# A change to a kernel

A Trainium2 kernel in Tile. Each change is traced through the code before it is run; then its result is given, and at the end why.

## The reference

~~~python
import numpy as np
import jax
import jax.numpy as jnp
def _softmax(x, axis=-1):
    return jax.nn.softmax(x, axis=axis)
def _gelu(x):
    return jax.nn.gelu(x, approximate=True)
def _silu(x):
    return jax.nn.silu(x)
def _sigmoid(x):
    return jax.nn.sigmoid(x)
def _layernorm(x, axis=-1, eps=1e-05):
    m = jnp.mean(x, axis=axis, keepdims=True)
    v = jnp.var(x, axis=axis, keepdims=True)
    return (x - m) / jnp.sqrt(v + eps)
def _scatter_add(tgt, idx, src, axis=0):
    return tgt.at[idx].add(src)
def _segment_sum(src, seg, n):
    return jax.ops.segment_sum(src, seg, n)
kernel_name = 'mk_recurrent_d1_jaxref_r8_4b7ec9'
def setup_inputs(seed: int=0):
    np.random.seed(seed)
    _w = jnp.asarray
    def _L0_attn_setup():
        import jax, jax.numpy as jnp
        import numpy as np
        import math
        B, L, D, H = (32, 64, 512, 32)
        HD = D // H
        key = jax.random.key(seed)
        ks = jax.random.split(key, 9)
        s = 1.0 / math.sqrt(D)
        return {'x': jax.random.normal(ks[0], (B, L, D), jnp.float32), 'Wq': jax.random.normal(ks[1], (D, D), jnp.float32) * s, 'bq': jax.random.normal(ks[2], (D,), jnp.float32) * s, 'Wk': jax.random.normal(ks[3], (D, D), jnp.float32) * s, 'bk': jax.random.normal(ks[4], (D,), jnp.float32) * s, 'Wv': jax.random.normal(ks[5], (D, D), jnp.float32) * s, 'bv': jax.random.normal(ks[6], (D,), jnp.float32) * s, 'Wo': jax.random.normal(ks[7], (D, D), jnp.float32) * s, 'bo': jax.random.normal(ks[8], (D,), jnp.float32) * s}
    _L0_attn_in = _L0_attn_setup()
    def _L0_ffn_setup():
        import jax, jax.numpy as jnp
        import numpy as np
        BATCH, TOK, DIM, OUT = (4, 256, 512, 512)
        E, R, TOP_K = (8, 16, 2)
        SCALING = 16.0 / R
        key = jax.random.key(seed)
        ks = jax.random.split(key, 6)
        return {'x': jax.random.normal(ks[0], (BATCH, TOK, DIM), dtype=jnp.float32), 'W_base': jax.random.normal(ks[1], (OUT, DIM), dtype=jnp.float32) / np.sqrt(DIM), 'b_base': jax.random.normal(ks[2], (OUT,), dtype=jnp.float32) * 0.01, 'W_gate': jax.random.normal(ks[3], (E, DIM), dtype=jnp.float32) * 0.01, 'A': jax.random.normal(ks[4], (E, R, DIM), dtype=jnp.float32) / np.sqrt(DIM), 'B': jax.random.normal(ks[5], (OUT, OUT // OUT * R * 0 + R), dtype=jnp.float32)[None].repeat(E, 0) * 0.0 + jax.random.normal(ks[5], (E, OUT, R), dtype=jnp.float32) * 0.02}
    _L0_ffn_in = _L0_ffn_setup()
    _d = {'L0_attn_x': _L0_attn_in['x'], 'L0_attn_Wq': _L0_attn_in['Wq'], 'L0_attn_bq': _L0_attn_in['bq'], 'L0_attn_Wk': _L0_attn_in['Wk'], 'L0_attn_bk': _L0_attn_in['bk'], 'L0_attn_Wv': _L0_attn_in['Wv'], 'L0_attn_bv': _L0_attn_in['bv'], 'L0_attn_Wo': _L0_attn_in['Wo'], 'L0_attn_bo': _L0_attn_in['bo'], 'L0_ffn_W_base': _L0_ffn_in['W_base'], 'L0_ffn_b_base': _L0_ffn_in['b_base'], 'L0_ffn_W_gate': _L0_ffn_in['W_gate'], 'L0_ffn_A': _L0_ffn_in['A'], 'L0_ffn_B': _L0_ffn_in['B']}
    _x0 = _d['L0_attn_x']
    _d['L0_attn_x'] = jax.random.normal(jax.random.fold_in(jax.random.key(seed), 1), (2, 1024, 512), dtype=_x0.dtype)
    del _x0
    return _d
def reference(L0_attn_x, L0_attn_Wq, L0_attn_bq, L0_attn_Wk, L0_attn_bk, L0_attn_Wv, L0_attn_bv, L0_attn_Wo, L0_attn_bo, L0_ffn_W_base, L0_ffn_b_base, L0_ffn_W_gate, L0_ffn_A, L0_ffn_B):
    def _L0_attn_ref(x, Wq, bq, Wk, bk, Wv, bv, Wo, bo):
        import jax, jax.numpy as jnp
        import numpy as np
        import math
        B, L, D, H = (32, 64, 512, 32)
        HD = D // H
        b, l, d = x.shape
        h, hd = (H, HD)
        q = (x @ Wq.T + bq).reshape(b, l, h, hd).transpose(0, 2, 1, 3)
        k = (x @ Wk.T + bk).reshape(b, l, h, hd).transpose(0, 2, 1, 3)
        v = (x @ Wv.T + bv).reshape(b, l, h, hd).transpose(0, 2, 1, 3)
        scores = jnp.einsum('bhqd,bhkd->bhqk', q, k) / math.sqrt(hd)
        causal = jnp.tril(jnp.ones((l, l), bool))
        scores = jnp.where(causal, scores, -jnp.inf)
        att = jax.nn.softmax(scores, axis=-1)
        out = jnp.einsum('bhqk,bhkd->bhqd', att, v)
        out = out.transpose(0, 2, 1, 3).reshape(b, l, d)
        return out @ Wo.T + bo
    def _L0_ffn_ref(x, W_base, b_base, W_gate, A, B):
        import jax, jax.numpy as jnp
        import numpy as np
        BATCH, TOK, DIM, OUT = (4, 256, 512, 512)
        E, R, TOP_K = (8, 16, 2)
        SCALING = 16.0 / R
        result = jnp.einsum('bnd,od->bno', x, W_base) + b_base
        logits = jnp.einsum('bnd,ed->bne', x, W_gate)
        probs = jax.nn.softmax(logits.astype(jnp.float32), axis=-1)
        top_p, top_i = jax.lax.top_k(probs, TOP_K)
        top_p = top_p / jnp.sum(top_p, axis=-1, keepdims=True)
        top_p = top_p.astype(x.dtype)
        route_w = jnp.sum(jax.nn.one_hot(top_i, E, dtype=x.dtype) * top_p[..., None], axis=-2)
        h = jnp.einsum('bnd,erd->bner', x, A)
        hw = h * route_w[..., None]
        delta = jnp.einsum('bner,eor->bno', hw, B)
        return result + delta * SCALING
    x = L0_attn_x
    xn = _layernorm(x, axis=-1)
    s = _L0_attn_ref(xn, L0_attn_Wq, L0_attn_bq, L0_attn_Wk, L0_attn_bk, L0_attn_Wv, L0_attn_bv, L0_attn_Wo, L0_attn_bo)
    g = _silu(_L0_ffn_ref(xn, L0_ffn_W_base, L0_ffn_b_base, L0_ffn_W_gate, L0_ffn_A, L0_ffn_B))
    x = x + s * g
    return x
~~~

## The kernel

This version passes the check below. Parts that the changes do not touch are left out, as marked.

~~~python
from contextlib import ExitStack
import concourse.bass as bass
import concourse.tile as tile
from concourse import mybir
from concourse.masks import make_identity
from concourse._compat import with_exitstack
F32 = mybir.dt.float32
F32R = mybir.dt.float32r
BF16 = mybir.dt.bfloat16
I32 = mybir.dt.int32
AF = mybir.ActivationFunctionType
ALU = mybir.AluOpType
# ... lines 13 to 15 left out
P = 128
D = 512
H = 32
HD = 16
HP = 32
VS = HD + 1
VW = H * VS + HP - VS
NG = H // 4
KC = D // P
E = 8
R = 16
ER = E * R
LN_EPS = 1e-5
NEG = -3.0e38
NF = 2 + 4 * 2 * 4
# ... lines 31 to 38 stand in the diff
            for a in (*args, *named.values()):
                if hasattr(a, "shape"):
                    n = 1
# ... lines 42 to 48 stand in the diff
def attn_gated_block(ctx: ExitStack, tc: tile.TileContext, *args):
# ... lines 50 to 57 left out
            general(general_ctx, tc, *args)
# ... lines 59 to 64 stand in the diff
    TT = C // P
    ctx.enter_context(tc.manual_schedule(engines=ENGINES))
    cst = ctx.enter_context(tc.tile_pool(name="cst", bufs=1))
    sb = ctx.enter_context(tc.tile_pool(name="sb", bufs=2))
    small = ctx.enter_context(tc.tile_pool(name="small", bufs=3))
    ps_s = ctx.enter_context(tc.tile_pool(name="ps_s", bufs=2, space=PSUM))
    dram = ctx.enter_context(tc.tile_pool(name="dram", bufs=2, space=bass.MemoryType.DRAM))
    ps_mm = ctx.enter_context(tc.tile_pool(name="ps_mm", bufs=2, space=PSUM))
    ps_av = ctx.enter_context(tc.tile_pool(name="ps_av", bufs=2, space=PSUM))
    def chunk_tile(b, c):
        return sb.tile([P, TT, D], F32, tag="x", bufs=1, name=f"x_{b}_{c}")
# ... lines 76 to 87 left out
    def pair_up(t):
# ... lines 89 to 95 stand in the diff
    def load_whole(src, name):
        t = sb.tile([P, KC, D], F32, tag="xnT", bufs=3, name=name)
# ... lines 98 to 103 left out
    b_rows = sb.tile([2 * KC, P], F32, tag="hl", bufs=1, name="b_rows")
    nc.scalar.dma_start(out=b_rows[0:KC], in_=bq.rearrange("(kc p) -> kc p", p=P))
    nc.scalar.dma_start(out=b_rows[KC : 2 * KC], in_=bk.rearrange("(kc p) -> kc p", p=P))
    wqks = [load_qk(0)]
# ... lines 108 to 132 left out
    b_sb = cst.tile([P, 2 * KC], F32, name="b_sb")
    bq_sb, bk_sb = b_sb[:, 0:KC], b_sb[:, KC : 2 * KC]
    b_less = cst.tile([P, KC], F32, name="b_less")
    b_pair = cst.tile([P, 2 * KC], F32, name="b_pair")
# ... lines 137 to 140 left out
    for par in range(2):
        ve.tensor_reduce(
            half[:, par : par + 1],
            ident.rearrange("p (s a d) -> p a s d", a=2, d=HD)[:, par],
# ... lines 145 to 156 stand in the diff
        allow_small_or_imprecise_dtypes=True,
    )
    ones = cst.tile([P, 1], F32, name="ones")
    nc.gpsimd.memset(ones, 1.0)
    W = C // HD
    dens = cst.tile([P, NB * KC * NC - 1, W], F32, name="dens")
    rc_last = cst.tile([P, 2, TT, 4], F32, name="rc_last")
    MM = 0.853
    WAIT = object()
    PAUSE = object()
    turned_at, now = {}, [0]
    xns, xnTs, kTs, qTs, vs, gs, oTs, kfs = {}, {}, {}, {}, {}, {}, {}, []
# ... lines 169 to 199 left out
    SQ = 32
    NS = P // SQ
    def layernorm_task(b, c):
# ... lines 203 to 212 left out
        for _ in range(3 if b else 2):
# ... lines 214 to 220 left out
        xnT = sb.tile([P, KC, C], F32, tag="xnT", bufs=3, name=f"xnT_{b}_{c}")
        for k0 in range(0, KC, 2):
            sq = sb.tile([P, 2, NS, TT, SQ], F32, tag="sq", bufs=1, name="sq")
            for t in range(TT):
                yield PAUSE
                ve.transpose(
                    out=sq[:, :, :, t],
                    in_=tiles[t][:, k0 * P : (k0 + 2) * P].rearrange(
                        "p (k q d) -> p k q d", k=2, q=NS
# ... lines 230 to 239 stand in the diff
                        out=xnT[q * SQ : (q + 1) * SQ, k0 : k0 + 2].rearrange(
                            "d k (i m) -> d k i m", i=NS
# ... lines 242 to 252 stand in the diff
        kT = sb.tile([P, C], F32, tag="kf", bufs=2, name="kf_0_0_0")
        xnTs[0, 0], qTs[0, 0, 0] = xnT, qT
        kfs.append(kT)
        pq = ps_av.tile([P, C], F32, tag="av", name="pq_first")
        pk = ps_av.tile([P, C], F32, tag="av", name="pk_first")
        def turn(t):
            pt = mm_tile("pt_x")
            for k in range(KC):
# ... lines 261 to 267 stand in the diff
        def project_first(ps, w, t):
            cols = slice(t * P, (t + 1) * P)
# ... lines 270 to 273 left out
        def queries(par):
            ve.tensor_scalar(
                qT[:, par], pq, bq_sb[:, 0:1], half[:, par : par + 1], ALU.add, ALU.mult
# ... lines 277 to 283 stand in the diff
        s0 = yield from statistics(first[0 : 1])
        s1 = yield from statistics(first[1 : 2])
# ... lines 286 to 292 stand in the diff
        s3 = yield from statistics(first[3 : 4])
        transform(2, s2)
        project_first(pk, wqks[0][:, 3 * KC :], 0)
# ... lines 296 to 310 left out
        kTs[0, 0, 0] = sb.tile([P, 2, C], F32R, tag="kT", bufs=4, name="kT_0_0_0")
        low = sb.tile([P, C], F32, tag="rb", bufs=1, name="low_0_0_0")
        def apart():
            ve.stream_shuffle(low, kT, PAIRED)
# ... lines 315 to 326 stand in the diff
                pq, lhsT=wqks[oc][:, k, :], rhs=xnT[:, k, :], start=k == 0, stop=k == KC - 1
# ... lines 328 to 380 stand in the diff
            matmul(
                ps,
                lhsT=xnT[:, k, t * P : (t + 1) * P],
# ... lines 384 to 397 left out
    def v_task(b, i):
        if not first_v:
            first_v.append(value_tile(b, 0))
        pv = mm_tile("pv")
        for _ in project(pv, b, i, wv_sb):
            yield MM
        ve.tensor_add(
            heads(first_v[0])[:, i, :, 0:HD],
            pv.rearrange("p (h r) -> p h r", h=H),
            bv_sb.rearrange("p (h r) -> p h r", h=H),
        )
        vs[b, i] = first_v[0][:, i]
        yield MM
    BK = C // 2
# ... lines 412 to 442 left out
    def combine_task(name, given=None):
        src, bias = weights[name]
        w = given or load_whole(src, f"w_{name}")
        for _ in range(0 if given else 3):
            yield WAIT
        at = {
            (i, j): w[:, 2 * i : 2 * i + 2, BK * j : BK * j + BK]
            for i in range(2) for j in range(2)
# ... lines 451 to 458 stand in the diff
    def issue_parts():
# ... lines 460 to 475 left out
    def qk_weights_task(n):
        oc = n % KC
# ... lines 478 to 480 left out
        else:
            if n >= 2:
# ... lines 483 to 486 left out
                yield WAIT
            w = wqks[n]
            yield from four_sums(
                {(i, j): w[:, 4 * j + 2 * i : 4 * j + 2 * i + 2] for i in range(2) for j in range(2)},
# ... lines 491 to 496 stand in the diff
        qk_ready[n] = now[0] + (2 if n >= KC else 0)
        yield WAIT
# ... lines 499 to 508 left out
        def place(n):
            s[n] = sb.tile([P, 2, BK], F32, tag=f"sum{n}", bufs=1, name=f"asum{n}")
            return s[n]
# ... lines 512 to 528 left out
    def block_task(k, slot, final, more=None):
        name, b, c = stages[k]
        at = tokens(k)
        bias = weights[name][1]
# ... lines 533 to 603 left out
    def qk_blocks_task(k):
# ... lines 605 to 611 stand in the diff
        place = {"11": 0, "21": 2, "12": 4, "22": 6, "t1": 8, "t2": 10, "t3": 12, "t4": 14}
        def product(name, a):
            ps = mm_tile(name)[:, 0:BK]
            n = place[PARTS[made[k]]]
# ... lines 616 to 619 left out
        def add(o, ps, t, more=0.0):
# ... lines 621 to 632 left out
        add(keys[0], p5, keys[0])
        add(keys[1], p5, q[1])
        yield MM
# ... lines 636 to 642 stand in the diff
    def values_task(k):
        _, b, c = stages[k]
# ... lines 645 to 650 left out
    def block_of(t):
# ... lines 652 to 658 stand in the diff
                matmul(
                    ps[:, t * BK : t * BK + BK],
                    lhsT=hwTs[b, c][:, :, 2 * i + t],
                    rhs=wB_sb[:, BK * j : BK * j + BK],
# ... lines 663 to 665 left out
        def final(i, j):
            for x in [x for x in later if x[1].__name__ == "multiply"]:
# ... lines 668 to 686 stand in the diff
        def load():
# ... lines 688 to 695 stand in the diff
                if len(xts) < 4:
                    load()
            later.append((now[0] + 1, store))
# ... lines 699 to 701 left out
    g_tiles = {}
    def routed_task(b, c):
        hl = hls.pop((b, c))
# ... lines 705 to 709 left out
        def over(t):
            return t.unsqueeze(2).to_broadcast([P, TT, E])
        mx = each("mx")
        ve.tensor_reduce(mx, lg, AX.X, ALU.max)
# ... lines 714 to 720 stand in the diff
            key = every(f"key{n}")
            ve.tensor_tensor(key, p, over(m), ALU.is_equal)
            ve.tensor_tensor(
                key, key, rev.unsqueeze(1).to_broadcast([P, TT, E]), ALU.mult
# ... lines 725 to 747 left out
        sq = sb.tile([P, NS, TT, SQ], F32, tag="sq", bufs=1, name="hsq")
        ve.transpose(
# ... lines 750 to 769 stand in the diff
        hl = sb.tile([P, TT, ER + E], F32, tag="hl", bufs=1, name="hl")
        for t in range(TT):
# ... lines 772 to 778 stand in the diff
    def outputs(b, c):
        if (b, c) not in oTs:
            oTs[b, c] = sb.tile([P, KC, C], F32, tag="oT", name=f"oT_{b}_{c}")
        return oTs[b, c]
    def post(n, b, oc, c, avs):
# ... lines 784 to 788 left out
        back = dram.tile([2, 4, C], F32, tag="back", name="back")
        def leave():
            for par, t in enumerate((o, avs)):
                nc.sync.dma_start(
                    out=den[par].rearrange("s j w -> s (j w)"), in_=t[HD - par :: HP]
# ... lines 794 to 805 stand in the diff
            for par in range(2):
                nc.sync.dma_start(out=avs[HD - par :: HP], in_=back[par])
        def finish():
            rb = sb.tile([P, C], F32, tag="rb", bufs=1, name="rb")
# ... lines 810 to 829 stand in the diff
            ve.reciprocal(rc[:, a], pt2[:, a, :, HD - a])
# ... lines 831 to 839 left out
    turns, turned, posts, posted, later, patient, last_out = [], [], {}, [], [], [], []
# ... lines 841 to 848 left out
# ... lines 849 to 857 stand in the diff
            out=xt, in_=x[b, c * C : (c + 1) * C].rearrange("(t p) d -> p t d", p=P)
        )
        for t in range(TT):
            bases[t] = xt[:, t]
# ... lines 862 to 885 left out
        for _ in project_out(po, b, c, t, 0, KC):
# ... lines 887 to 891 left out
        for _ in project_out(po, b, c, t, 0, KC - 1):
# ... lines 893 to 931 left out
        steps = []
        for par in range(2):
# ... lines 934 to 941 left out
        steps = []
        for par in range(2):
# ... lines 944 to 951 left out
    units = [(b, oc, c) for b in range(NB) for oc in range(KC) for c in range(NC)]
    for n in range(1, 2 * KC * NB, 4):
        units[n], units[n + 1] = units[n + 1], units[n]
    plan, starts = [], {}
    for u in units:
# ... lines 957 to 963 stand in the diff
            self.due, self.steps, self.cost, self.after = due, steps, cost, after
            self.takes, self.frees, self.uses = dict(takes), dict(frees), uses
            self.ready = ready or (lambda: True)
            self.begun = self.waiting = False
            self.left = cost
            for u in uses:
                users[u] = users.get(u, 0) + 1
            tasks.append(self)
# ... lines 972 to 998 left out
    def stage(task, what, due, cost, takes, uses, ready, frees=()):
# ... lines 1000 to 1015 left out
    for b in range(NB):
        for c in range(NC):
            s0 = starts[b, 0, c]
            xn = [("xnT", b, c)]
            if not b and not c:
                room["x"] -= 1
# ... lines 1022 to 1036 stand in the diff
                elif oc or b or c:
                    stage(
                        qk_blocks_task, ("qk", b, c, oc), starts[b, oc, c] - 5, 7 * MM, takes, xn,
                        turned_,
                    )
            if not b and not c:
# ... lines 1043 to 1049 stand in the diff
                    3, combine_task("v", wv_sb), 0.0, after=5, uses=[("xnT", "wv")],
                )
                for n, name in enumerate(("gate", "out")):
                    Task(
                        (20, 31)[n], combine_task(name), 0.0, after=(9, 22)[n], takes={"xnT": 1},
                        frees={"xnT": 1}, ready=lambda n=n: len(combined) > n,
# ... lines 1056 to 1068 left out
            Task(
                done - 16 - early, route_task(b, c), TT * KC * MM * (ER + E) / D, takes={"hl": 1}, uses=xn,
                ready=turned_,
            )
            Task(
                done - 14 - early, routed_task(b, c), 0.0, takes={"hwT": 1}, frees={"hl": 1},
                ready=lambda u=(b, c): now[0] > projected_at.get(u, now[0]),
# ... lines 1076 to 1087 stand in the diff
                before = starts[b, KC - 1, c] + 2
                Task(len(plan) - 9, bases_task(b, c), 0.0, after=before - 12, takes={"xnT": 2})
                n = len(units) - 3
                Task(len(plan) - 12, test_task(0, n, 0), 0.0, after=before - 10)
# ... lines 1092 to 1112 left out
    for k, task in summed.items():
        task.due = staged[k].due - int(staged[k].cost / 1.7) + 1 if k else -9
    tasks.sort(key=lambda x: x.due)
    total = sum(x.cost for x in tasks)
# ... lines 1117 to 1123 stand in the diff
        if not 0 < n < len(plan):
# ... lines 1125 to 1137 stand in the diff
        for x in tasks:
            x.waiting = False
    def fill(n):
# ... lines 1141 to 1147 stand in the diff
            turns.remove(turn)
            turn[1]()
        begin = len(plan) - 3
        even = (total - spent) / max(1, len(plan) - n)
# ... lines 1152 to 1158 left out
        share = spent + even
# ... lines 1160 to 1167 left out
        while True:
            free = [x for x in tasks if x.cost and x.released(n)]
            if not free or free[0].due > n + 1:
                due = [x.steps.__name__ for x in tasks if x.cost and x.due <= n + 1]
                if due:
# ... lines 1173 to 1205 stand in the diff
        for x in [x for x in tasks if not x.cost]:
            if not x.released(n):
                continue
# ... lines 1209 to 1213 left out
            x.waiting = said is WAIT
        clock[0] = begins
        issue_parts()
        for _ in range(1 if active or len(plan) - 5 < n < len(plan) else 2):
# ... lines 1218 to 1221 left out
        for par, kt, q0, _, _ in plan[n][1]:
            last_pieces.setdefault((par, q0 == C - P), []).append((n, kt, q0))
    def scores(n):
        (b, oc, c), pieces, _, _ = plan[n]
        ss = [ps_s.tile([P, 2, C], F32, tag="s", name=f"s{p}") for p in range(2)]
        for m, (par, kt, q0, w, col) in enumerate(pieces):
# ... lines 1228 to 1231 left out
            for half_ in range(halves):
                for s in range(4):
                    rows = slice(32 * s, 32 * s + 32)
                    nc.tensor.matmul(
                        ss[s // 2][:, s % 2, col : col + w],
                        lhsT=keys[rows, kt % TT * P : kt % TT * P + P],
                        rhs=q[rows, halves * par + half_, q0 : q0 + w],
                        start=m + half_ == 0,
# ... lines 1240 to 1248 stand in the diff
        (b, oc, c), pieces, _, _ = plan[n]
        cols = [col for _, kt, q0, _, col in pieces if kt * P == c * C + q0]
# ... lines 1251 to 1267 stand in the diff
            avs_now.clear()
        ends = (b, oc, c) == units[-1]
        closed = []
        for par, kt, q0, w, col in pieces:
# ... lines 1272 to 1289 left out
        ve.ready = clock[0] + 2.0
# ... lines 1291 to 1315 left out
    for n, ((b, oc, c), _, _, is_last) in enumerate(plan):
# ... lines 1317 to 1356 left out
):
    nc = tc.nc
    NB, L, _ = x.shape
    NCH = L // 256
    cst = ctx.enter_context(tc.tile_pool(name="cst", bufs=1))
    sb = ctx.enter_context(tc.tile_pool(name="sb", bufs=2))
    small = ctx.enter_context(tc.tile_pool(name="small", bufs=3))
    ps_s = ctx.enter_context(tc.tile_pool(name="ps_s", bufs=2, space=PSUM))
    ps_mm = ctx.enter_context(tc.tile_pool(name="ps_mm", bufs=2, space=PSUM))
# ... lines 1366 to 1386 left out
    bk_sb = load_b(bk, "bk_sb")
# ... lines 1388 to 1403 left out
        pattern=[[-1, P]], channel_multiplier=1,
# ... lines 1405 to 1409 left out
        pattern=[[1, P]], channel_multiplier=-1,
# ... lines 1411 to 1413 left out
        rev, pattern=[[-1, E]], base=E, channel_multiplier=0,
# ... lines 1415 to 1423 left out
        kt = cst.tile([P, H, HP], F32, name=f"ktok{n}")
# ... lines 1425 to 1433 left out
        ve = small.tile([P, 1], F32, tag="ve", name="ve")
# ... lines 1435 to 1437 left out
        xn = sb.tile([P, D], F32, tag="xn", bufs=1, name="xn")
        nc.vector.tensor_scalar(xn, xt, mv[:, 0:1], rstd, ALU.subtract, ALU.mult)
        pt = ps_tr.tile([P, D], F32, tag="tr", name="pt_x")
        for k in range(KC):
            nc.tensor.transpose(pt[:, k * P : (k + 1) * P], xn[:, k * P : (k + 1) * P], ident)
        xnT = sb.tile([P, KC, P], F32, tag="xnT", name="xnT")
        nc.scalar.copy(xnT.rearrange("p k t -> p (k t)"), pt)
        return xnT
    def project(ps, xnT, w, stop=True):
# ... lines 1447 to 1451 left out
        ph = ps_mm.tile([P, D], F32, tag="mm", name="ph")
# ... lines 1453 to 1460 left out
        pr = small.tile([P, E], F32, tag="pr", name="pr")
# ... lines 1462 to 1491 left out
        pt = ps_tr.tile([P, D], F32, tag="tr", name="pt_h")
        nc.tensor.transpose(pt[:, 0:P], hw.rearrange("p e r -> p (e r)"), ident)
        hwT = sb.tile([P, P], F32, tag="hwT", name="hwT")
# ... lines 1495 to 1517 left out
        kT = sb.tile([P, NG, 256], F32, tag="kT", bufs=5, name=f"kT_{b}_{c}")
        kTs.append(kT)
        qT = sb.tile([P, NG, 256], F32, tag="qT", name=f"qT_{b}_{c}")
# ... lines 1521 to 1644 left out
                    pt = sb.tile([P, 2, 512], F32, tag="pt", bufs=4, name="pt")
# ... lines 1646 to 1665 left out
            rc = small.tile([P, 2, 4], F32, tag="rc", name="rc")
# ... lines 1667 to 1691 left out
        def __init__(self, b, c):
            self.gen, self.said = front(b, c), None
# ... lines 1694 to 1707 left out
        qT, gs = cur.rest()
# ... lines 1709 to 1751 left out
~~~

## The check

Each version is built for the chip and then run in the instruction-level simulator with its race detector on. The run must end, and the outputs must be finite and agree with the reference within bounds. A version can fail by a data race, a semaphore race, a deadlock, NaN or inf, wrong values, a read of memory that it has not written, or a refusal by the build. The simulator fills memory that was never written with NaN and refuses most reads of bytes that still belong to an earlier tile. Tile gives a tile its slot at its first write; tiles of one tag take their slots in the order in which the code first writes them, while other ready work may be reordered; a deadlock over slots is found when the kernel is built.

## Change 1, to the kernel above

~~~diff
--- before.py
+++ after.py
@@ -31,8 +31,8 @@
 WARM = 3
 Z_LOW, Z_HIGH = 1.0e-20, 1.0e20
 class Metered:
-    def __init__(self, engine):
-        self.engine, self.ready, self.free = engine, 0.0, 0.0
+    def __init__(self, engine, rate=930):
+        self.engine, self.ready, self.free, self.rate = engine, 0.0, 0.0, rate
     def __getattr__(self, name):
         def run(*args, **named):
             sizes = [1]
@@ -42,7 +42,7 @@
                     for k in a.shape[1:]:
                         n *= k
                     sizes.append(n)
-            self.free = max(self.free, self.ready) + 0.09 + max(sizes) / 930
+            self.free = max(self.free, self.ready) + 0.09 + max(sizes) / self.rate
             return getattr(self.engine, name)(*args, **named)
         return run
 @with_exitstack
@@ -59,6 +59,7 @@
 def direct(ctx, tc, sound, x, wq, wk, wv, wo, wb, wa, wg, wB, bq, bk, bv, bo, bb, out):
     nc = tc.nc
     ve = Metered(nc.vector)
+    act = Metered(nc.scalar, 1020)
     NB, L, _ = x.shape
     C = 512
     NC = L // C
@@ -89,7 +90,7 @@
         raw, paired = (
             t[:, i * KC : (i + 2) * KC].rearrange("p k o -> p (k o)") for i in (2, 0)
         )
-        nc.scalar.copy(
+        act.copy(
             paired.rearrange("p (g r a) -> p g a r", a=2, r=HD),
             raw.rearrange("p (g a r) -> p g a r", a=2, r=HD),
         )
@@ -145,12 +146,6 @@
             AX.XY,
             ALU.add,
         )
-    causal = cst.tile([P, P], F32, name="causal")
-    nc.gpsimd.memset(causal, 1.0)
-    nc.gpsimd.affine_select(
-        out=causal, in_=causal, compare_op=ALU.is_ge, fill=0.0, base=0,
-        pattern=[[1, P]], channel_multiplier=-1,
-    )
     rev = cst.tile([P, E], F32, name="rev")
     nc.gpsimd.iota(
         rev, pattern=[[-1, E]], base=E, channel_multiplier=0,
@@ -230,10 +225,11 @@
                     ),
                 )
             scr = dram.tile([NS, SQ, 2, NS, TT * SQ], F32, tag="scr", name="scr")
-            nc.sync.dma_start(
-                out=scr.rearrange("i d k q m -> (i d) (k q m)"),
-                in_=sq.rearrange("p k q t r -> p (k q t r)"),
-            )
+            def store(sq=sq, scr=scr):
+                nc.sync.dma_start(
+                    out=scr.rearrange("i d k q m -> (i d) (k q m)"),
+                    in_=sq.rearrange("p k q t r -> p (k q t r)"),
+                )
             def place(k0=k0, scr=scr):
                 for q in range(NS):
                     nc.sync.dma_start(
@@ -242,11 +238,12 @@
                         ),
                         in_=scr[:, :, :, q].rearrange("i d k m -> d k i m"),
                     )
-            later.append((now[0] + 1, place))
+            later.append((now[0] + b, store))
+            later.append((now[0] + b + 1, place))
             for _ in range(0 if k0 else 1 + b):
                 yield WAIT
         xnTs[b, c] = xnT
-        turned_at[b, c] = now[0]
+        turned_at[b, c] = now[0] + b
     def first_task():
         xnT = sb.tile([P, KC, C], F32, tag="xnT", bufs=3, name="xnT_0_0")
         qT = sb.tile([P, 2, C], F32, tag="qT", bufs=2, name="qT_0_0_0")
@@ -261,7 +258,7 @@
                 nc.tensor.transpose(
                     pt[:, k * P : (k + 1) * P], first[t][:, k * P : (k + 1) * P], ident
                 )
-            nc.scalar.copy(
+            act.copy(
                 xnT[:, :, t * P : (t + 1) * P], pt.rearrange("p (k t) -> p k t", k=KC)
             )
             turned_at[0, 0] = now[0] - 5
@@ -277,7 +274,7 @@
             )
         def keys(t0, t1):
             cols = slice(t0 * P, t1 * P)
-            nc.scalar.activation(kT[:, cols], pk[:, cols], AF.Identity, bias=bk_sb[:, 0:1])
+            act.activation(kT[:, cols], pk[:, cols], AF.Identity, bias=bk_sb[:, 0:1])
         def transform(t, s):
             normalize(first[t : t + 1], *s)
             turn(t)
@@ -286,7 +283,7 @@
         transform(0, s0)
         b_ps = mm_tile("b_ps")[:, 0 : 2 * KC]
         nc.tensor.transpose(b_ps, b_rows, ident[0 : 2 * KC, 0 : 2 * KC])
-        nc.scalar.copy(b_sb, b_ps)
+        act.copy(b_sb, b_ps)
         s2 = yield from statistics(first[2 : 3])
         transform(1, s1)
         project_first(pq, wqks[0][:, 2 * KC : 3 * KC], 0)
@@ -315,12 +312,18 @@
             split_keys(kTs[0, 0, 0], low, low)
             later.append((now[0] + 1, lambda: place_keys(kTs[0, 0, 0], low)))
         later.append((0, lambda: pair_up(wqks[1])))
-        later.append((3, lambda: pair_up(wqks[0])))
-        later.append((3, apart))
+        paired = lambda: pair_up(wqks[0])
+        costs[paired], costs[apart] = (1.1, 5), (1.1, 6)
+        later.append((3, paired))
+        later.append((4, apart))
         yield 2 * MM
     def qk_task(b, oc, c):
         xnT = xnTs[b, c]
         qk_begun.append((b, oc, c))
+        qT, kT = split_tiles(b, oc, c)
+        qf = sb.tile([P, C], F32, tag="qf", bufs=2, name=f"qf_{b}_{oc}_{c}")
+        kf = sb.tile([P, C], F32, tag="kf", bufs=2, name=f"kf_{b}_{oc}_{c}")
+        bias_q, bias_k = (b_pair[:, n + oc : n + oc + 1] for n in (0, KC))
         pq = mm_tile("pq")
         for k in range(KC):
             matmul(
@@ -328,53 +331,66 @@
             )
             if k < KC - 1:
                 yield MM
-        qf = sb.tile([P, C], F32, tag="qf", bufs=1, name=f"qf_{b}_{oc}_{c}")
-        nc.scalar.activation(qf, pq, AF.Identity, bias=b_pair[:, oc : oc + 1])
+        act.activation(qf, pq, AF.Identity, bias=bias_q)
+        split_queries(qT, qf)
         yield MM
         pk = mm_tile("pk")
         for k in range(KC):
             matmul(
                 pk, lhsT=wqks[oc][:, KC + k, :], rhs=xnT[:, k, :], start=k == 0, stop=k == KC - 1
             )
+            if k == KC - 2:
+                copy_remainder(qT)
+                later.append((now[0], lambda: place_queries(qT)))
             if k < KC - 1:
                 yield MM
-        kf = sb.tile([P, C], F32, tag="kf", bufs=2, name=f"kf_{b}_{oc}_{c}")
-        nc.scalar.activation(kf, pk, AF.Identity, bias=b_pair[:, KC + oc : KC + oc + 1])
+        if c:
+            act.activation(
+                kT, pk.unsqueeze(1).to_broadcast([P, 2, C]), AF.Identity, bias=bias_k
+            )
+            ve.tensor_scalar(kf, pk, bias_k, None, ALU.add)
+            ve.tensor_tensor(kf, kf, kT[:, 0].bitcast(F32), ALU.subtract)
+        else:
+            act.activation(kf, pk, AF.Identity, bias=bias_k)
+            split_keys(kT, kf, kf)
+        later.append((now[0], lambda: place_keys(kT, kf)))
         qk_done[b, oc, c] = now[0]
-        splits.append((now[0], lambda: split(b, oc, c, qf, kf, 0)))
         yield MM
     def split_keys(kT, kf, low):
-        nc.scalar.activation(kT, kf.unsqueeze(1).to_broadcast([P, 2, C]), AF.Copy)
+        act.activation(kT, kf.unsqueeze(1).to_broadcast([P, 2, C]), AF.Copy)
         ve.tensor_tensor(low, kf, kT[:, 0].bitcast(F32), ALU.subtract)
     def place_keys(kT, low):
         for par in range(2):
             nc.sync.dma_start(out=kT[1 - par :: 2, par].bitcast(F32), in_=low[par::2])
-    def split(b, oc, c, qf, kf, wait=1):
+    def split_tiles(b, oc, c):
         qT = sb.tile([P, 4, C], F32R, tag="qT", bufs=2, name=f"qT_{b}_{oc}_{c}")
         kT = sb.tile([P, 2, C], F32R, tag="kT", bufs=4, name=f"kT_{b}_{oc}_{c}")
         qTs[b, oc, c], kTs[b, oc, c] = qT, kT
+        return qT, kT
+    def split_queries(qT, qf):
+        high = qT.rearrange("p (a h) c -> p a h c", a=2)[:, :, 0]
+        act.activation(high, qf.unsqueeze(1).to_broadcast([P, 2, C]), AF.Copy)
+        ve.tensor_tensor(qT[:, 1], qf, qT[:, 0].bitcast(F32), ALU.subtract)
+    def copy_remainder(qT):
+        act.activation(qT[:, 3], qT[:, 1].bitcast(F32), AF.Copy)
+    def place_queries(qT):
+        for par in range(2):
+            both = qT[:, 2 * par : 2 * par + 2].bitcast(F32)
+            nc.sync.dma_start(out=both[1 - par :: 2], in_=both[par::2])
+    def split(b, oc, c, qf, kf):
+        qT, kT = split_tiles(b, oc, c)
         split_keys(kT, kf, kf)
         def queries():
-            high = qT.rearrange("p (a h) c -> p a h c", a=2)[:, :, 0]
-            nc.scalar.activation(high, qf.unsqueeze(1).to_broadcast([P, 2, C]), AF.Copy)
-            ve.tensor_tensor(qT[:, 1], qf, qT[:, 0].bitcast(F32), ALU.subtract)
+            split_queries(qT, qf)
             room["acc"] += 1
+            later.append((now[0] + 1, remainder))
         def remainder():
-            nc.scalar.activation(qT[:, 3], qT[:, 1].bitcast(F32), AF.Copy)
-        def place():
-            for par in range(2):
-                both = qT[:, 2 * par : 2 * par + 2].bitcast(F32)
-                nc.sync.dma_start(out=both[1 - par :: 2], in_=both[par::2])
-        if wait:
-            later.append((now[0] + 1, queries))
-            later.append((now[0] + 1, lambda: place_keys(kT, kf)))
-            later.append((now[0] + 2, remainder))
-            later.append((now[0] + 3, place))
-        else:
-            queries()
-            place_keys(kT, kf)
-            remainder()
-            place()
+            copy_remainder(qT)
+            later.append((now[0] + 1, lambda: place_queries(qT)))
+        by = starts[b, oc, c]
+        costs[queries], costs[remainder] = (1.1, by - 4), (0.6, by - 3)
+        later.append((now[0] + 1, queries))
+        later.append((now[0] + 1, lambda: place_keys(kT, kf)))
     def project(ps, b, i, w, stop=True):
         xnT, t = xnTs[b, i // TT], i % TT
         for k in range(KC):
@@ -451,8 +467,9 @@
         }
         yield from four_sums(at, {int(t[1]): at[p] for t, p in IN_PLACE.items()})
         kept = dram.tile([P, KC, D], F32, tag=f"kept_{name}", bufs=1, name="kept")
+        ve.tensor_tensor(bias[:, BK:D], bias[:, BK:D], bias[:, 0:BK], ALU.subtract)
+        yield WAIT
         nc.sync.dma_start(out=kept, in_=w)
-        ve.tensor_tensor(bias[:, BK:D], bias[:, BK:D], bias[:, 0:BK], ALU.subtract)
         combined[name], kept_at[name] = kept, now[0]
         for _ in range(2):
             yield WAIT
@@ -491,6 +508,7 @@
                 {t: w[:, 2 * KC + 2 * t - 2 : 2 * KC + 2 * t] for t in range(1, 5)},
             )
             qk_kept[oc] = dram.tile([P, 4 * KC, P], F32, tag=f"kept_qk{oc}", bufs=1, name="kept")
+            yield WAIT
             nc.sync.dma_start(out=qk_kept[oc], in_=w)
             for _ in range(2):
                 yield WAIT
@@ -605,7 +623,7 @@
         _, b, c, oc = stages[k]
         at, w = tokens(k), wqks[b * KC + oc]
         qk_begun.append((b, oc, c))
-        qf = sb.tile([P, C], F32, tag="qf", bufs=1, name=f"qf_{b}_{oc}_{c}")
+        qf = sb.tile([P, C], F32, tag="qf", bufs=2, name=f"qf_{b}_{oc}_{c}")
         kf = sb.tile([P, C], F32, tag="kf", bufs=2, name=f"kf_{b}_{oc}_{c}")
         q, keys = ([t[:, i * BK : i * BK + BK] for i in range(2)] for t in (qf, kf))
         less, bias = b_less[:, oc : oc + 1], b_pair[:, KC + oc : KC + oc + 1]
@@ -636,7 +654,7 @@
         add(keys[0], product("q3", s[3]), keys[0])
         yield MM
         add(q[1], product("q4", at(1, 1)), q[1], less)
-        splits.append((now[0] + 1, lambda: split(b, oc, c, qf, kf)))
+        splits.append((now[0] + 1, lambda: split(b, oc, c, qf, kf), (b, oc, c)))
         qk_done[b, oc, c] = now[0]
         ended[0] += 1
         yield MM
@@ -652,7 +670,10 @@
         return lambda i, j: t[:, 2 * i : 2 * i + 2, BK * j : BK * j + BK]
     def gate_task(k):
         _, b, c = stages[k]
-        gt = sb.tile([P, TT, D], F32, tag="g", bufs=2, name=f"g_{b}_{c}")
+        gt = sb.tile([P, TT, D], F32, tag="g", bufs=1, name=f"g_{b}_{c}")
+        away = (b, c) != (NB - 1, NC - 1)
+        kept = dram.tile([P, TT, D], F32, tag="kept_g", name="kept_g") if away else None
+        stored = []
         g = block_of(gt)
         def more(ps, i, j, start):
             for t in range(2):
@@ -668,19 +689,25 @@
                 later.remove(x)
                 x[1]()
             sg = sb.tile([P, 2, BK], F32, tag="tmp", bufs=1, name="sg")
-            nc.scalar.activation(sg, g(i, j), AF.Tanh, scale=0.5)
+            act.activation(sg, g(i, j), AF.Tanh, scale=0.5)
             def multiply():
                 ve.scalar_tensor_tensor(g(i, j), sg, 1.0, g(i, j), ALU.add, ALU.mult)
+                if away:
+                    later.append((now[0] + 1, store))
+            def store():
+                nc.sync.dma_start(out=block_of(kept)(i, j), in_=g(i, j))
+                stored.append((i, j))
+                if len(stored) == 4:
+                    g_tiles[b, c] = kept
             later.append((now[0] + 1, multiply))
         yield from block_task(k, g, final, more)
         for t in range(TT):
             gs[b, c * TT + t] = gt[:, t]
-        g_tiles[b, c] = gt
     def out_task(k):
         _, b, c = stages[k]
         y, g = block_of(chunk_tile(b, c)), block_of(g_tiles[b, c])
         order = [(0, 0), (1, 1), (0, 1), (1, 0)]
-        xts = {}
+        xts, gts = {}, {}
         def block(t, i, j):
             rows = slice(c * C + BK * i, c * C + BK * i + BK)
             return t[b, rows, BK * j : BK * j + BK].rearrange("(t p) o -> p t o", p=P)
@@ -688,8 +715,10 @@
             i, j = order[len(xts)]
             xts[i, j] = sb.tile([P, 2, BK], F32, tag="xr", name=f"xr_{b}_{c}_{i}{j}")
             nc.sync.dma_start(out=xts[i, j], in_=block(x, i, j))
+            gts[i, j] = sb.tile([P, 2, BK], F32, tag="gr", name=f"gr_{b}_{c}_{i}{j}")
+            nc.sync.dma_start(out=gts[i, j], in_=g(i, j))
         def final(i, j):
-            ve.scalar_tensor_tensor(y(i, j), y(i, j), 0.5, g(i, j), ALU.mult, ALU.mult)
+            ve.scalar_tensor_tensor(y(i, j), y(i, j), 0.5, gts[i, j], ALU.mult, ALU.mult)
             ve.tensor_tensor(y(i, j), y(i, j), xts[i, j], ALU.add)
             def store():
                 nc.sync.dma_start(out=block(out, i, j), in_=y(i, j))
@@ -714,7 +743,7 @@
         pr = every("pr")
         ve.tensor_tensor(pr, lg, over(mx), ALU.subtract)
         yield WAIT
-        nc.scalar.activation(pr, pr, AF.Exp)
+        act.activation(pr, pr, AF.Exp)
         def top(p, n):
             m = each(f"m{n}")
             ve.tensor_reduce(m, p, AX.X, ALU.max)
@@ -750,20 +779,23 @@
             out=sq.rearrange("p q t r -> p t q r"),
             in_=hw.rearrange("p t (q d) -> p t q d", q=NS),
         )
-        hwT = sb.tile([P, NS, TT, SQ], F32, tag="hwT", bufs=1, name="hwT")
+        hwT = sb.tile([P, NS, TT, SQ], F32, tag="hwT", bufs=2, name="hwT")
         scr = dram.tile([NS, SQ, NS, TT * SQ], F32, tag="hscr", name="hscr")
-        nc.sync.dma_start(
-            out=scr.rearrange("i d q m -> (i d) (q m)"), in_=sq.rearrange("p q t r -> p (q t r)")
-        )
+        def store():
+            nc.sync.dma_start(
+                out=scr.rearrange("i d q m -> (i d) (q m)"),
+                in_=sq.rearrange("p q t r -> p (q t r)"),
+            )
         def place():
             for q in range(NS):
                 nc.sync.dma_start(
                     out=hwT[q * SQ : (q + 1) * SQ].rearrange("d i t r -> d i (t r)"),
                     in_=scr[:, :, q].rearrange("i d m -> d i m"),
                 )
-        later.append((now[0] + 1, place))
+        later.append((now[0] + 1, store))
+        later.append((now[0] + 2, place))
         hwTs[b, c] = hwT
-        turned_at[b, c, "h"] = now[0]
+        turned_at[b, c, "h"] = now[0] + 1
     hls, hwTs, projected_at = {}, {}, {}
     qk_begun = [(0, 0, 0)]
     def route_task(b, c):
@@ -772,7 +804,7 @@
             ph = mm_tile("ph")[:, 0 : ER + E]
             for _ in project(ph, b, c * TT + t, wag_sb):
                 yield MM * (ER + E) / D
-            nc.scalar.copy(hl[:, t], ph)
+            act.copy(hl[:, t], ph)
             yield MM * (ER + E) / D
         hls[b, c] = hl
         projected_at[b, c] = now[0]
@@ -794,12 +826,14 @@
                 )
         def spread():
             nc.sync.dma_start(out=dens[:, u], in_=den.rearrange("a s j w -> (a s j) w"))
+        def give_back(rc):
+            nc.sync.dma_start(
+                out=back.rearrange("a s (j w) -> (a s j) w", w=W), in_=rc
+            )
         def merge():
             rc = small.tile([P, W], F32, tag="rc", bufs=1, name="rc")
             ve.reciprocal(rc, dens[:, u])
-            nc.sync.dma_start(
-                out=back.rearrange("a s (j w) -> (a s j) w", w=W), in_=rc
-            )
+            later.append((now[0] + wait, lambda: give_back(rc)))
             ve.tensor_scalar(avs, avs, half[:, 1:2], None, ALU.mult)
             ve.scalar_tensor_tensor(o, o, half[:, 0:1], avs, ALU.mult, ALU.add)
         def collect():
@@ -810,20 +844,20 @@
             ve.stream_shuffle(rb, avs, [HD] * HD + [HD - 1] * HD)
             ve.tensor_tensor(o, o, rb, ALU.mult)
             posts.setdefault((b, c), []).append(now[0])
-        wait = 0 if (b, oc, c) == units[-2] else 1
+        wait = 0 if (b, oc, c) in (units[-2], (NB - 1, KC - 1, 0)) else 1
         later.append((n + 2, leave))
         later.append((n + 3, spread))
         if wait:
             patient.extend((merge, finish))
         later.append((n + 4 + wait, merge))
-        later.append((n + 5 + wait, collect))
-        later.append((n + 7 + wait, finish))
+        later.append((n + 5 + 2 * wait, collect))
+        later.append((n + 7 + 2 * wait, finish))
     def post_tile(b, oc, c, t, avs):
         pt2 = mm_tile("pt_o")[:, 0 : 2 * P].rearrange("p (a s r) -> p a s r", a=2, s=4)
         for a in avs:
             nc.tensor.transpose(pt2[:, a].rearrange("p s r -> p (s r)"), avs[a], ident)
         if not last_out:
-            last_out.append(sb.tile([P, TT, P], F32, tag="qf", bufs=1, name="olast"))
+            last_out.append(sb.tile([P, TT, P], F32, tag="qf", bufs=2, name="olast"))
         rc = rc_last[:, :, t]
         heads = last_out[0][:, t].rearrange("p (s a d) -> p a s d", s=4, a=2)
         for a in avs:
@@ -849,9 +883,9 @@
     def turn_last(b, c, t):
         pt = mm_tile("pt_y")[:, 0:P]
         nc.tensor.transpose(pt, last_out[0][:, t], ident)
-        nc.scalar.copy(oTs[b, c][:, KC - 1, t * P : t * P + P], pt)
+        act.copy(oTs[b, c][:, KC - 1, t * P : t * P + P], pt)
         turned.append(t)
-    bases, whole_wo, splits = {}, [], []
+    bases, whole_wo, splits, costs = {}, [], [], {}
     def bases_task(b, c):
         xt = sb.tile([P, TT, D], F32, tag="xnT", bufs=3, name="x_last")
         nc.sync.dma_start(
@@ -957,7 +991,7 @@
         starts[u] = len(plan)
         steps = unit_steps(u[2]) if u != units[-1] else last_steps(u[2])
         plan += [(u, s, n == 0, n == len(steps) - 1) for n, s in enumerate(steps)]
-    room = {"x": 1, "xnT": 2, "qT": 2, "kT": 4, "v": 3, "hl": 1, "hwT": 1, "g": 2, "acc": 1}
+    room = {"x": 1, "xnT": 2, "qT": 2, "kT": 4, "v": 3, "hl": 1, "hwT": 2, "g": 1, "acc": 2}
     users = {}
     class Task:
         def __init__(self, due, steps, cost, after=-9, takes=(), ready=None, frees=(), uses=()):
@@ -1022,15 +1056,15 @@
                 Task(1, first_task(), 8 * MM, takes={"xnT": 1, "qT": 1, "kT": 1}, uses=xn)
             else:
                 Task(
-                    s0 - 12 if b else -9, layernorm_task(b, c), 0.0, after=s0 - (40 if c == 0 else 30) if b else -9,
+                    s0 - 12 if b else -9, layernorm_task(b, c), 0.0, after=s0 - (44 if c == 0 else 30) if b else -9,
                     takes={"x": 1, "xnT": 1}, frees={"x": 1},
                 )
-            turned_ = lambda u=(b, c): now[0] > turned_at.get(u, now[0]) + 3
+            turned_ = lambda u=(b, c): now[0] > turned_at.get(u, now[0]) + (3 if u[0] else 2)
             for oc in range(KC):
                 takes = {"acc": 1}
                 if (b, oc, c) in units[1:3]:
                     Task(
-                        starts[b, oc, c] - (1 if c else 2), qk_task(b, oc, c), 8 * MM, takes=takes, uses=xn,
+                        starts[b, oc, c] - (1 if c else 2), qk_task(b, oc, c), 8 * MM, takes=takes | {"qT": 1, "kT": 1}, uses=xn, frees=takes,
                         ready=lambda u=units[units.index((b, oc, c)) - 1], t=turned_: u in qk_begun
                         and t() and (u == units[0] or now[0] >= starts[units[1]]),
                     )
@@ -1043,7 +1077,7 @@
                 room["v"] -= 1
                 for t in range(TT):
                     Task(
-                        s0 + (1, 3, 5, 3)[t], v_task(b, t), 4 * MM, uses=xn + [("xnT", "wv")],
+                        s0 + (1, 2.9, 5, 2.9)[t], v_task(b, t), 4 * MM, uses=xn + [("xnT", "wv")],
                         ready=turned_,
                     )
                 Task(
@@ -1076,12 +1110,12 @@
             )
             stage(
                 gate_task, ("gate", b, c), done - (4 if (b, c) != (NB - 1, NC - 1) else 17), 18 * MM, {"g": 1}, xn + [("hwT", b, c)],
-                lambda u=(b, c, "h"): now[0] > turned_at.get(u, now[0]) + 2,
+                lambda u=(b, c, "h"): now[0] > turned_at.get(u, now[0]) + 2, {"g": 1},
             )
             if (b, c) != (NB - 1, NC - 1):
                 by = min(len(plan) - 3, done + (21 if c else 22 if b else 30))
                 stage(
-                    out_task, ("out", b, c), by, 14 * MM, {"x": 1}, [("g", b, c)],
+                    out_task, ("out", b, c), by, 14 * MM, {"x": 1}, [],
                     lambda b=b, c=c: normalized(b, c) == KC and (b, c) in g_tiles, {"x": 1},
                 )
             else:
@@ -1117,7 +1151,7 @@
     last_work = 13 * MM
     spent = 0.0
     late, active = [], []
-    SV = 1.65
+    SV = 1.9
     clock = [15.0]
     def late_by(n, begins, more):
         free = ve.free + more
@@ -1125,13 +1159,7 @@
             return free - begins
         if plan[n - 1][3] and plan[n - 1][0] != units[-1]:
             free = max(free, begins + 2.0) + 1.3
-        m = mask_time(n)
-        if m:
-            free = max(max(free, begins + 2.0) + m / 2, begins + 3.0) + m / 2
         return free - (begins + SV + 1.7 + 0.7)
-    def mask_time(n):
-        _, _, c = plan[n][0]
-        return 0.68 * sum(kt * P == c * C + q0 for _, kt, q0, _, _ in plan[n][1])
     def turn_late():
         late.sort(key=lambda x: x[0])
         late.pop(0)[1]()
@@ -1141,7 +1169,6 @@
         nonlocal spent
         now[0], begun_at = n, spent
         within = 0 <= n < len(plan)
-        causal_here = within and mask_time(n)
         for x in tasks:
             x.waiting = False
         for turn in [turn for turn in turns if turn[0] <= n]:
@@ -1173,33 +1200,31 @@
                     assert late, (n, due)
                     turn_late()
                     continue
-                if not free or spent + (MM / 2 if causal_here or n < 12 else MM / 8) >= share:
+                if not free or spent + (MM / 2 if n < 12 else MM / 8) >= share:
                     break
             task = active[0] if active else free[0]
-            if (
-                task.steps.__name__ == "qk_blocks_task" and task.due > n + 1
-                and causal_here and spent - begun_at > 1.5 * MM
-            ):
-                break
             active[:] = [task]
-            ve.ready = clock[0] + SV + spent - begun_at + MM
+            ve.ready = act.ready = clock[0] + SV + spent - begun_at + MM
             cost = task.step()
             if cost is None or cost is WAIT:
                 task.waiting = True
                 active.clear()
             else:
                 spent += cost
-        ve.ready = 0.0
+        ve.ready = act.ready = 0.0
         begins = clock[0] + max(2.3, SV + spent - begun_at)
         enough = lambda: late_by(n + 1, begins, 0.65) > 0
+        calm = lambda more: act.free + more < begins + 0.75
         for x in [x for x in splits if x[0] <= n]:
-            if room["qT"] and room["kT"]:
+            if room["qT"] and room["kT"] and (calm(1.1) or n >= starts[x[2]] - 5):
                 splits.remove(x)
                 room["qT"] -= 1
                 room["kT"] -= 1
                 x[1]()
         for x in [x for x in later if x[0] <= n]:
             if x[0] == n and x[1] in patient and enough():
+                continue
+            if x[1] in costs and not calm(costs[x[1]][0]) and n < costs[x[1]][1]:
                 continue
             later.remove(x)
             x[1]()
@@ -1240,9 +1265,10 @@
                         stop=m == len(pieces) - 1 and half_ == halves - 1,
                     )
         pts = []
+        act.ready = clock[0] + 0.7
         for pair in range(2):
             pt = sb.tile([P, 2, C], F32, tag="pt", bufs=3, name="pt")
-            nc.scalar.activation(pt, ss[pair], AF.Exp, scale=0.25)
+            act.activation(pt, ss[pair], AF.Exp, scale=0.25)
             pts.append(pt)
         return pts
     def masked(n, pt):
@@ -1251,17 +1277,17 @@
         if cols:
             gap = cols[-1] - cols[0]
             for pair in range(2):
-                ve.ready = clock[0] + 2.0 + pair
                 if gap == C // 2:
-                    d = pt[pair].rearrange("p h (m q) -> p h m q", m=2)[:, :, :, 0:P]
-                    mask = causal.unsqueeze(1).unsqueeze(1).to_broadcast([P, 2, 2, P])
+                    ds = [pt[pair].rearrange("p h (m q) -> p (h m) q", m=2)[:, :, 0:P]]
                 elif gap:
-                    d = pt[pair].rearrange("p h (m q) -> p h m q", q=P)[:, :, 0::3, :]
-                    mask = causal.unsqueeze(1).unsqueeze(1).to_broadcast([P, 2, 2, P])
+                    ds = [pt[pair][:, h].rearrange("p (m q) -> p m q", q=P)[:, 0::3] for h in range(2)]
                 else:
-                    d = pt[pair][:, :, cols[0] : cols[0] + P]
-                    mask = causal.unsqueeze(1).to_broadcast([P, 2, P])
-                ve.tensor_tensor(d, d, mask, ALU.mult)
+                    ds = [pt[pair][:, :, cols[0] : cols[0] + P]]
+                for d in ds:
+                    nc.gpsimd.affine_select(
+                        out=d, in_=d, compare_op=ALU.is_ge, fill=0.0, base=0,
+                        pattern=[[0, d.shape[1]], [1, P]], channel_multiplier=-1,
+                    )
     def values(n, pt):
         (b, oc, c), pieces, is_first, is_last = plan[n]
         if is_first:
~~~

### Trace

1. The diff, hunk by hunk.
- `Metered` gains `rate`; `act = Metered(nc.scalar, 1020)` wraps ScalarE calls for a build-time time estimate.
- `causal` goes; `masked` uses `nc.gpsimd.affine_select` in place on `pt`.
- `layernorm_task`: the `scr` store becomes a closure in `later`.
- `first_task`: `paired` and `apart` get entries in `costs`.
- `qk_task`: `qT`, `kT` are made up front, `qf` bufs 1 to 2, and the split is written inline.
- `combine_task`, `qk_weights_task`: a `WAIT` before the kept store.
- `gate_task`: `g` bufs 1, a DRAM copy `kept_g`; `out_task` loads `gr` tiles.
- `routed_task`: deferred store, `hwT` bufs 2.
- `post`: the rc-to-`back` DMA becomes `give_back`, queued by `merge`; offsets of `collect` and `finish` change.
- `room`, task readiness, `SV` and the loops of `fill` change.

2. Mask. For `gap == C // 2`, "p h (m q) -> p (h m) q" makes [P, 4, 256], and `[:, :, 0:P]` gives [P, 4, 128]; steps 512 and 256 fold into one. For the other gap, `0::3` of four blocks gives blocks 0 and 3. Pattern `[[0, d.shape[1]], [1, P]]` with multiplier -1 keeps q >= partition, as the removed `causal` did. `pt` is `sb.tile`, so GpSimd does not touch PSUM, which the Trainium skill's PSUM page forbids. Tile orders ScalarE, GpSimd and TensorE on these bytes.

3. `qk_task`, c = 1. `act.activation(kT, pk.unsqueeze(1)...)` reads PSUM [P, 2, 512] and writes SBUF F32R. VectorE then reads `pk` into `kf` and subtracts `kT[:, 0]`. Both engines touch one bank; the language orders same-bank pairs within a tile. `place_keys` overwrites half of `kT` after the subtract. `copy_remainder(qT)` comes after `split_queries`, before `place_queries`. Nothing is read before it is written.

4. Space per partition: `g` loses 8192 bytes, `causal` 512. Added are `gr` 2 x 2048, the second `qf` 2048, the second `hwT` 2048: 8192. The net is -512 bytes, so no growth.

5. `kept_g`. Three chunks store to it. With 5-step and 13-step units, c = 0 of batch 0 finishes near step 46, so its out stage is due near 67, well before the gate of (1, 0) near 114. `g_tiles[b, c] = kept` is set only after four stores, and `out_task` is gated by `(b, c) in g_tiles`. The loads therefore follow the stores in code order.

6. `layernorm_task` store. For b = 0, `store` is queued at `now[0]` and `place` at `now[0] + 1`, in that list order. The task has cost 0 and its loop stands after the `later` loop, so both run in the following fill, store first. The second `sq` is written after that, since the task yielded `WAIT`. Closed by the append order.

7. `paired`. Its deadline is 5, and `later` runs after the costed tasks in fill(5), while one condition for the (0, 0, 1) task to begin is `now[0] >= starts[units[1]]`, which is 5. Is the paired half of `wqks[0]` read too early? Only if `calm(1.1)` is false at both 3 and 4; this depends on shares whose lines are left out. Possible, not shown.

8. `post`, with the same care for list order. One call appends in this order: `leave` (n+2), `spread` (n+3), `merge` (n+4+wait), `collect` (n+5+2*wait), `finish` (n+7+2*wait). `merge` when run does `later.append((now[0] + wait, lambda: give_back(rc)))`, so `give_back` lands at the end of `later`, behind `collect`.
The loop is `for x in [x for x in later if x[0] <= n]`, a snapshot in list order, so an entry added during the loop is not met in that pass.

9. Normal unit, wait = 1, n = 4, no delay: `merge` at 9, `give_back` due 10, `collect` due 11. Fill(10) writes `back`, fill(11) reads it. That order holds.
With `patient`: `if x[0] == n and x[1] in patient and enough()` defers `merge` to 10, so `give_back` is due 11. In fill(11) the list holds `collect` ahead of `give_back`, so the read is issued first. This needs a late VectorE estimate at that step, which cannot be computed from the printed lines.

10. Unit with wait = 0: `units[-2]` = (1, 2, 1) after the swaps, and (NB-1, KC-1, 0) = (1, 3, 0). With n the call's step:
- fill(n+4): `merge` runs, writes `rc`, and appends `(n+4, give_back)` at the end. The snapshot does not contain it.
- fill(n+5): the snapshot has `collect` (due n+5, appended at the `post` call) and then `give_back` (due n+4, appended later). `collect` runs first.
`collect` issues `nc.sync.dma_start(out=avs[HD - par :: HP], in_=back[par])`. `back` is `dram.tile(... tag="back")`, and its only printed writer is `give_back`. In the old code the write stood inside `merge`, ahead of `collect`, so the read found it.

11. Could something sort `later` or drain `give_back` in fill(n+4)? The printed loop does neither, and `gate_task` flushes only entries named "multiply". The hidden part of `fill` after the cost-0 loop shows no drain in its visible lines. Does Tile repair the order? It derives dependences from code order: a read that comes first makes the later write a write-after-read. So the read has no producer for this tile. Its bytes are unwritten.

12. Remaining places. `room["acc"]` 2 matches two `qf` slots; `qk_task` frees `acc` at its end, `queries` frees it for the block path. `hwT` room 2 matches its bufs. `kept` stores after a `WAIT` still precede their loads, since `combined[name]` is set after the store.

13. Weighing. Step 10 needs no timing luck: zero wait fixes the queue order for two units of the last batch. Step 9 may bring the same fault earlier, and step 7 is only possible. The forecast is a read of `back` before any write of that tile, met as an uninitialised or stale-tile read; NaN in the output would be the next form. The remaining doubt is the lines of `fill` and the main loop that are left out.

Verdict before the run: it reads memory that it has not written, or goes out of bounds (chance of passing: 17 in 100).

### Result

The version produced NaN or inf.

~~~text
NonfiniteError: back_6696 has 2048 nan elements, 100%
~~~

## Trying a fix

Step 10 found it, and step 9 its delayed form. Each `back[par]` read by `collect` holds 4 x 512 = 2048 elements, the count in the message for `back_6696`; all are NaN, so `give_back` had not written. The write must precede `collect` in both. Step 7 left a similar doubt about its deadline.

~~~diff
--- before.py
+++ after.py
@@ -314,5 +314,5 @@
         later.append((0, lambda: pair_up(wqks[1])))
         paired = lambda: pair_up(wqks[0])
-        costs[paired], costs[apart] = (1.1, 5), (1.1, 6)
+        costs[paired], costs[apart] = (1.1, 4), (1.1, 6)
         later.append((3, paired))
         later.append((4, apart))
@@ -834,5 +834,8 @@
             rc = small.tile([P, W], F32, tag="rc", bufs=1, name="rc")
             ve.reciprocal(rc, dens[:, u])
-            later.append((now[0] + wait, lambda: give_back(rc)))
+            if wait:
+                later.insert(0, (now[0] + wait, lambda: give_back(rc)))
+            else:
+                give_back(rc)
             ve.tensor_scalar(avs, avs, half[:, 1:2], None, ALU.mult)
             ve.scalar_tensor_tensor(o, o, half[:, 0:1], avs, ALU.mult, ALU.add)
~~~

With `wait` 0 the write is issued inside `merge`, one step before `collect`. With `wait` 1 it heads the list, so even a delayed `merge` puts it ahead of `collect` in the shared pass. `rc` has one slot, but merges stand far enough apart. Deadline 4 runs `paired` before step 5. No space is added. The main risk is a second fault in late steps or in left-out lines, such as wrong values or a race. Chance of passing: 80 in 100.

The patched version passed the check.

The run confirms that `back` is now written before it is read; the patched version was not run on a chip. The patch cures the fault and gives up only the deferral of `give_back` for zero wait and one step of leeway for `paired`. No run tested the `insert` or the deadline of 4 alone, so neither is proven needed. That the merges "stand far enough apart" for `rc` rests on unit lengths from left-out lines.

## Why change 1 failed

The rule comes from the code: the due entries of `later` run in list order over a snapshot, even where a later entry has the earlier due step. An entry appended during a pass is met in the next one at the earliest, and there it stands behind a due reader queued before it. Dependences follow code order, so no wait can mend it; the NaN fill is the checker's.

Before the change the write to `back` stood inside `merge`, which ran ahead of `collect`.

A chip would be harmed (not run): `avs` would take whatever bytes `back` held, and `finish` multiplies by them.

The trace in hindsight. The cause was right: step 10 decided it. The trace expected a refused read first and NaN as the next form; the message shows NaN.

Step 5 is false: "due near 67". For b = 0, c = 0 the code gives `done + 30`, so its own 46 leads to 76; still before 114.

Step 12's reason, "`combined[name]` is set after the store", covers `combine_task` only: `qk_kept[oc]` is set before its store, and `qk_ready[n]` after.

Steps 5 and 7 take unit lengths from left-out lines. The patched version closes the path of step 9's deferred `merge`, so its pass does not tell whether that ever occurred.

To carry over. When a direct write becomes a callback appended to a work list, compare its due step and its list position with those of the already queued reader, separately for every delay value, zero included.
